# A change to a kernel

A Trainium2 kernel in raw Bass. Each change is traced through the code before it is run; then its result is given, and at the end why.

## The inputs

From the reference program:

~~~python
kernel_name = 'mk_adaln_d2_jaxref_r8_d8c63c'
~~~

The reference program's inputs, by name, type and shape:

~~~text
L0_attn_x: float32 [16, 256, 128]
L0_attn_Wattn: float32 [128, 384]
L0_attn_battn: float32 [384]
L0_attn_Wproj: float32 [128, 128]
L0_attn_bproj: float32 [128]
L0_attn_embk: float32 [128, 8]
L0_attn_embv: float32 [128, 8]
L0_ffn_gate_w: float32 [128, 8]
L0_ffn_c_fc: float32 [8, 128, 512]
L0_ffn_fc_bias: float32 [8, 1, 512]
L0_ffn_c_proj: float32 [8, 512, 128]
L0_ffn_proj_bias: float32 [8, 1, 128]
L0_c: float32 [16, 128]
L0_wmod: float32 [128, 768]
L1_attn_wq: float32 [128, 128]
L1_attn_bq: float32 [128]
L1_attn_wk: float32 [128, 128]
L1_attn_bk: float32 [128]
L1_attn_wv: float32 [128, 128]
L1_attn_bv: float32 [128]
L1_attn_wo: float32 [128, 128]
L1_attn_bo: float32 [128]
L1_attn_wi1: float32 [64, 128]
L1_attn_bi1: float32 [64]
L1_attn_wi2: float32 [1, 64]
L1_attn_bi2: float32 [1]
L1_ffn_Wr: float32 [128, 8]
L1_ffn_br: float32 [8]
L1_ffn_Wi: float32 [8, 128, 512]
L1_ffn_bi: float32 [8, 512]
L1_ffn_Wg: float32 [8, 128, 512]
L1_ffn_bg: float32 [8, 512]
L1_ffn_Wo: float32 [8, 512, 128]
L1_ffn_bo: float32 [8, 128]
L1_ffn_gamma: float32 [8, 128]
L1_ffn_beta: float32 [8, 128]
L1_c: float32 [16, 128]
L1_wmod: float32 [128, 768]
~~~

## The kernel

This version passes the check below. Parts that the changes do not touch are left out, as marked.

~~~python
from contextlib import ExitStack
import concourse.bass as bass
from concourse import mybir
ALU = mybir.AluOpType
ACT = mybir.ActivationFunctionType
AX = mybir.AxisListType
F32 = mybir.dt.float32
I32 = mybir.dt.int32
U32 = mybir.dt.uint32
BF16 = mybir.dt.bfloat16
P = 128
B, T, C, H = 16, 256, 128, 16
HD = C // H
NTOK = B * T
NT = NTOK // P
# ... lines 16 to 25 left out
E = 8
def view(ap, offset, dims):
    return bass.AP(ap.tensor, ap.offset + offset, [list(ap.ap[0])] + dims)
def wait(eng, sem, value):
    if isinstance(value, int) and value <= 0:
        return
    eng.wait_ge(sem, value)
def phase_semaphore(nc, k, name):
    sem = nc.alloc_semaphore(name)
# ... lines 35 to 41 left out
class Chain:
    def __init__(self, eng, sem):
        self.eng, self.sem, self.n = eng, sem, 0
    def __call__(self, ins):
        self.n += 1
        ins.then_inc(self.sem, 1)
        self.eng.wait_ge(self.sem, self.n)
def norm_phase(nc, k, name, layer, which, beside, r=None):
    shift_i, scale_i = 3 * which, 3 * which + 1
    with ExitStack() as ctx:
        def sb(n, s, dt=F32):
            return ctx.enter_context(nc.sbuf_tensor(n + name, s, dt))
        def sem(n):
            return phase_semaphore(nc, k, n + name)
# ... lines 56 to 68 left out
        block = ctx.enter_context(nc.Block())
# ... lines 70 to 138 left out
        def _(act):
            for n in range(NCH + (3 if r else 2)):
# ... lines 141 to 144 left out
                if 1 <= n <= NCH and n % 2 == 0:
# ... lines 146 to 148 left out
                    for j in range(4):
                        t = 4 * c + j
                        m = act.activation(normed[:, c % 3, j * P:(j + 1) * P], ps_in[:, c % 3, j * P:(j + 1) * P], ACT.Identity,
                                           scale=rstd[:, t:t + 1], bias=shift[:, t:t + 1])
                    m.then_inc(norm_act, 1)
                if 2 <= n < NCH + 2:
                    c = n - 2
                    act.wait_ge(back, c + 1)
                    for s in range(CH // T):
                        b = c * (CH // T) + s
                        m = act.activation(k.hT[:, b * T:(b + 1) * T], ps_out[:, c % 2, s * T:(s + 1) * T], ACT.Identity,
                                           scale=k.mod[:, layer, scale_i, b:b + 1], bias=k.mod[:, layer, shift_i, b:b + 1])
# ... lines 161 to 175 left out
def spread(sp, a, b, paced=None):
    for z in range(2):
        for t in range(TB):
            if paced and t % 4 == 0:
                sp.wait_ge(paced, NP * (b - 2) + 2 * z + t // 4 + 1)
            at = 64 * z + HD * t
# ... lines 182 to 193 left out
def open_phase(nc, d, k, a):
    with ExitStack() as ctx:
        def sb(n, s, dt=F32):
            return ctx.enter_context(nc.sbuf_tensor(n, s, dt))
        def sem(n):
            return phase_semaphore(nc, k, n)
# ... lines 200 to 220 left out
        pool_step, dve_step = sem("pool_step0"), sem("dve_step0")
        exp_ready, silu_ready, cond_turned, cond_copied, mod_ready, mod_done = (
            sem(n) for n in ("exp_ready", "silu_ready", "cond_turned", "cond_copied", "mod_ready", "mod_done"))
# ... lines 224 to 229 left out
        block = ctx.enter_context(nc.Block())
# ... lines 231 to 392 left out
        def _(act):
            def modulate(n):
# ... lines 395 to 397 left out
                for s in range(CH // T):
                    b = n * (CH // T) + s
                    m = act.activation(k.hT[:, b * T:(b + 1) * T], ps_h[:, n % 2, s * T:(s + 1) * T], ACT.Identity,
                                       scale=k.mod[:, 0, 1, b:b + 1], bias=k.mod[:, 0, 0, b:b + 1])
# ... lines 402 to 405 left out
            for i in range(NCH + 3):
                if i < NCH:
                    act.wait_ge(var_ready, i + 1)
                    act.activation(std[:, 4 * i:4 * i + 4], moments[:, 4 * i:4 * i + 4, 1], ACT.Sqrt,
                                   bias=k.eps[:, 0:1]).then_inc(std_ready, 1)
                if 1 <= i <= EARLY:
# ... lines 412 to 414 left out
                    for j in range(4):
                        t = 4 * n + j
                        m = act.activation(normed[:, n % 2, j * P:(j + 1) * P], x_rows[:, t, :], ACT.Identity,
                                           scale=rstd[:, t:t + 1], bias=shift[:, t:t + 1])
# ... lines 419 to 500 left out
def rel_attention_phase(nc, k, a):
    with ExitStack() as ctx:
        def sb(n, s, dt=F32):
            return ctx.enter_context(nc.sbuf_tensor(n, s, dt))
        def sem(n):
            return phase_semaphore(nc, k, n)
# ... lines 507 to 525 left out
        block = ctx.enter_context(nc.Block())
# ... lines 527 to 530 left out
        def place(m):
# ... lines 532 to 558 left out
        def _(sp):
            for b in range(2, B):
                if b % 2 == 0:
                    sp.wait_ge(a.q_out[b // 2], 16)
                sp.wait_ge(a.rel_ready, b - 1)
                spread(sp, a, b, score)
# ... lines 565 to 612 left out
        def _(pe):
            def scores(m):
# ... lines 615 to 628 left out
                for s in range(2):
                    for hp in range(2):
                        for i in range(4):
                            for z in range(2):
                                tile = 4 * (2 * j + s) + i
                                near = slice(max(0, TB * tile - NREL), TB * (tile + 1))
                                at = T + TB * z - TB * tile
# ... lines 636 to 772 left out
        def _(act):
# ... lines 774 to 777 left out
            def copy(m):
                j, t = m % NP, turns(m)
                for unit in units(m):
                    act.wait_ge(turned, t + 1)
                    for row, to, n, ch, s in unit:
                        act.activation(probT[to:to + n, store(m, ch), :, (2 * j + s) % 4, :],
                                       ps_t[row:row + n, t % 2, :].rearrange("p (g c) -> p g c", g=GROUPS),
                                       ACT.Copy).then_inc(copied, 1)
                    t += 1
            def copy_rel(m):
                act.wait_ge(rel_done, m + 1)
                wait(act, rel_masked, m - 2)
                act.activation(rel_raw[:, m % 3, :], ps_r[:, 0:T], ACT.Copy).then_inc(rel_copied, 1)
            def gate(b):
                act.wait_ge(projd, b + 1)
                wait(act, added, b - 1)
                act.activation(upd[:, b % 2, :], ps_y[:, 0, :], ACT.Identity, scale=k.mod[:, 0, 2, b:b + 1],
                               bias=a.gate_bias[:, b:b + 1]).then_inc(gated, 1)
# ... lines 796 to 806 left out
KEPT = max(1, int(T * 0.3))
def sparse_loads(sp, d, a):
    def column(name, n):
# ... lines 810 to 813 left out
    sp.dma_start(a.bq[:, :], column("L1_attn_bq", P), allow_slow_non_contiguous=True).then_inc(a.w_in, 16)
    sp.dma_start(a.bo[:, :], column("L1_attn_bo", P), allow_slow_non_contiguous=True).then_inc(a.w_in, 16)
    sp.dma_start(a.bi1[:, :], column("L1_attn_bi1", C // 2), allow_slow_non_contiguous=True).then_inc(a.w_in, 16)
# ... lines 817 to 824 left out
def middle_phase(nc, k, r, a):
    with ExitStack() as ctx:
        def sb(n, s, dt=F32):
            return ctx.enter_context(nc.sbuf_tensor(n, s, dt))
        def sem(n):
            return phase_semaphore(nc, k, n)
# ... lines 831 to 833 left out
        before = sb("before", [P, 2, T])
        got, rows_in = r.got, r.rows_in
        part = sb("part", [P, 3, 4, C])
        both = sb("both", [P, 2, 4, C])
# ... lines 838 to 853 left out
        part_ready, both_ready, combined, added = sem("part_ready"), sem("both_ready"), sem("combined"), sem("added0")
# ... lines 855 to 857 left out
        w_turned, w_copied, wi2_ready, pool_step = sem("w_turned1"), sem("w_copied1"), sem("wi2_ready"), sem("pool_step_m")
        q_ready, kv_ready, hid_ready, imp_ready = sem("q_ready1"), sem("kv_ready1"), sem("hid_ready1"), sem("imp_ready1")
        q_copied, kv_copied, hid_copied, imp_copied = sem("q_copied1"), sem("kv_copied1"), sem("hid_copied1"), sem("imp_copied1")
        col_turned, col_ready, ranked, bq_ready = sem("col_turned"), sem("col_ready"), sem("ranked"), sem("bq_ready")
        block = ctx.enter_context(nc.Block())
# ... lines 863 to 866 left out
        def _(sp):
            for n in range(LEAD, NCH):
                choice_rows(sp, k, r, n)
        @block.gpsimd
        def _(pool):
            step = Chain(pool, pool_step)
            step(pool.memset(before[:, :, :], -TINY))
            step(pool.affine_select(out=before[:, :, :], in_=before[:, :, :], compare_op=ALU.is_gt, fill=0.0, base=0,
                                    pattern=[[P, 2], [-1, T]], channel_multiplier=1))
            step(pool.memset(a.head_mask[:, :], 1.0))
            for p in range(4):
                m = a.head_mask[4 * HD * p:4 * HD * (p + 1), :]
                step(pool.affine_select(out=m, in_=m, compare_op=ALU.is_ge, fill=0.0, base=0,
                                        pattern=[[-HD, 4]], channel_multiplier=1))
                step(pool.affine_select(out=m, in_=m, compare_op=ALU.is_ge, fill=0.0, base=HD - 1,
                                        pattern=[[HD, 4]], channel_multiplier=-1))
            pool.iota(a.places[:, :], [[1, KEPT]], base=0, channel_multiplier=0,
                      allow_small_or_imprecise_dtypes=True).then_inc(const_ready, 1)
        @block.tensor
        def _(pe):
# ... lines 887 to 930 left out
            pe.transpose(ps_kv[:, 0:C // 2], a.wi1_rows[:, :], k.ident[0:C // 2, 0:C // 2]).then_inc(w_turned, 1)
# ... lines 932 to 952 left out
        def _(act):
            def weigh(n):
                act.wait_ge(rows_in[n], 16 * TOPK)
                wait(act, both_ready, 4 * (n - 2))
                for j in range(4):
                    t = 4 * n + j
                    act.activation(part[:, n % 3, j, :], got[:, 0, t, :], ACT.Copy, scale=r.weight[:, t:t + 1]).then_inc(part_ready, 1)
            def deviation(n):
                act.wait_ge(var_ready, n + 1)
                act.activation(std[:, 4 * n:4 * n + 4], moments[:, 4 * n:4 * n + 4, 1], ACT.Sqrt,
                               bias=k.eps[:, 0:1]).then_inc(std_ready, 1)
            def normalize(n):
                act.wait_ge(shift_ready, n + 1)
                wait(act, back, n - 1)
                for j in range(4):
                    t = 4 * n + j
                    m = act.activation(normed[:, n % 2, j * P:(j + 1) * P], ps_in[:, n % 2, j * P:(j + 1) * P], ACT.Identity,
                                       scale=rstd[:, t:t + 1], bias=shift[:, t:t + 1])
                m.then_inc(norm_done, 1)
            def modulate(n):
                act.wait_ge(back, n + 1)
                wait(act, kv_ready, 2 * (n - 1))
                for s in range(CH // T):
                    b = n * (CH // T) + s
                    m = act.activation(hT[:, n % 2, s * T:(s + 1) * T], ps_out[:, s * T:(s + 1) * T], ACT.Identity,
                                       scale=k.mod[:, 1, 1, b:b + 1], bias=k.mod[:, 1, 0, b:b + 1])
                m.then_inc(h_ready, 1)
            def rectify(n):
                act.wait_ge(hid_ready, n + 1)
                wait(act, imp_ready, n - 1)
                act.activation(hid[:, n % 2, :], ps_i[0:C // 2, :], ACT.Relu, bias=a.bi1[:, 0:1]).then_inc(hid_copied, 1)
            def queries(n):
                act.wait_ge(q_ready, n + 1)
                act.activation(a.qT[:, n * CH:(n + 1) * CH], ps_q[:, :], ACT.Identity, scale=QK_SCALE,
                               bias=a.bq[:, 0:1]).then_inc(q_copied, 1)
            def importance(n):
                act.wait_ge(imp_ready, n + 1)
                act.activation(imp_row[:, n * CH:(n + 1) * CH], ps_i[:, :], ACT.Identity, bias=a.bi2[:, 0:1]).then_inc(imp_copied, 1)
            act.wait_ge(w_turned, 1)
            act.activation(w_T[:, :], ps_q[:, 0:3 * C], ACT.Copy).then_inc(w_copied, 1)
            act.activation(a.wo_T[:, :], ps_q[:, 3 * C:4 * C], ACT.Copy).then_inc(w_copied, 1)
            act.activation(wi1_T[:, :], ps_kv[:, 0:C // 2], ACT.Copy).then_inc(w_copied, 1)
# ... lines 995 to 1011 left out
        def _(dve):
# ... lines 1013 to 1030 left out
            def weigh(n):
                wait(dve, combined, n - 1)
                for j in range(4):
                    t = 4 * n + j
                    dve.wait_ge(part_ready, t + 1)
                    dve.scalar_tensor_tensor(out=both[:, n % 2, j, :], in0=got[:, 1, t, :], scalar=r.weight[:, NT + t:NT + t + 1],
                                             in1=part[:, n % 3, j, :], op0=ALU.mult, op1=ALU.add).then_inc(both_ready, 1)
            def invert(n):
                c = slice(4 * n, 4 * n + 4)
                dve.wait_ge(std_ready, n + 1)
                dve.reciprocal(rstd[:, c], std[:, c]).then_inc(rstd_ready, 1)
# ... lines 1042 to 1049 left out
            def rank(n):
# ... lines 1051 to 1055 left out
                wait(dve, ranked, n)
# ... lines 1057 to 1062 left out
                m.then_inc(ranked, 1)
            dve.tensor_scalar(wi2_rep[:, :], k.ones[0:C // 2, :], a.wi2[:, 0:1], None, ALU.mult).then_inc(wi2_ready, 1)
# ... lines 1065 to 1087 left out
def flat_pieces():
    pieces = []
    for h in range(4):
        r = 0
        while r < KEPT:
            c, at = divmod(KEPT * h + r, P)
# ... lines 1094 to 1097 left out
def sparse_attention_phase(nc, k, a):
    with ExitStack() as ctx:
        def sb(n, s, dt=F32):
            return ctx.enter_context(nc.sbuf_tensor(n, s, dt))
        def sem(n):
            return phase_semaphore(nc, k, n)
# ... lines 1104 to 1126 left out
        block = ctx.enter_context(nc.Block())
# ... lines 1128 to 1134 left out
        def _(sp):
            sp.wait_ge(values_clear, 1)
            for b in range(B):
                sp.wait_ge(v_ready, b + 1)
                wait(sp, gated, b - 2)
                for h, r, n, c, at in pieces:
                    sp.dma_start(view(v_flat[at:at + n, b % 3, c, :, :], HD * h, [[4 * HD, 4], [1, HD]]),
                                 view(v_rows[r:r + n, b % 2, :], HD * h, [[4 * HD, 4], [1, HD]])).then_inc(v_in[b % 2], 16)
# ... lines 1143 to 1207 left out
        def _(dve):
            def shift(m):
                s = view(ps_s[:, 0, :], 0, [[CH, 4], [KEPT, 4], [1, KEPT]])
                dve.wait_ge(score, m + 1)
                dve.tensor_reduce(neg_max[:, m % 2, :, :], s, AX.X, ALU.max, negate=True).then_inc(maxed, 1)
# ... lines 1213 to 1216 left out
            def row_sums(m):
                dve.wait_ge(expd, m + 1)
                dve.tensor_reduce(row_sum[:, m // 2 % 2, m % 2, :], prob[:, m % 2, :, :, :].rearrange("p g h r -> p (g h) r"),
                                  AX.X, ALU.add).then_inc(summed, 1)
            def invert(b):
                dve.wait_ge(summed, 2 * (b + 1))
                dve.reciprocal(row_inv[:, b % 2, :, :], row_sum[:, b % 2, :, :]).then_inc(inv_ready, 1)
# ... lines 1224 to 1237 left out
        def _(act):
            def split_values(b):
# ... lines 1240 to 1242 left out
                act.activation(k_rows[:, b % 2, :], ps_g[:, k_at:k_at + KEPT], ACT.Copy).then_inc(k_copied, 1)
                if b >= 2:
                    act.wait_ge(v_in[b % 2], 16 * len(pieces) * (b // 2))
                act.activation(v_rows[:, b % 2, :], ps_g[0:KEPT, v_at:v_at + C], ACT.Copy).then_inc(v_ready, 1)
# ... lines 1247 to 1250 left out
            def copy(m):
                b, u = m // 2, m % 2
                for c in range(CHUNKS):
                    t, n = CHUNKS * m + c, flat_rows(c)
                    act.wait_ge(turned, t + 1)
                    act.activation(probT[0:n, b % 2, c, :, u * P:(u + 1) * P],
                                   ps_t[0:n, t % 2, :].rearrange("p (g q) -> p g q", g=4), ACT.Copy).then_inc(copied, 1)
            def copy_inv(b):
                act.wait_ge(y_done, b + 1)
                act.activation(inv_y[:, :], ps_y[:, 1, :], ACT.Copy).then_inc(inv_copied, 1)
            def gate(b):
                act.wait_ge(projd, b + 1)
                wait(act, added, b - 1)
                act.activation(upd[:, b % 2, :], ps_y[:, 0, :], ACT.Identity, scale=k.mod[:, 1, 2, b:b + 1],
                               bias=a.gate_bias[:, b:b + 1]).then_inc(gated, 1)
# ... lines 1266 to 1315 left out
TOPK = 2
FF = 4 * C
FK = FF // P
# ... lines 1319 to 1321 left out
SC = NTOK * TOPK // P + E - 1
PAIR_TILES = (SC - E) // 2
XTILES = PAIR_TILES + SC - 2 * PAIR_TILES
# ... lines 1325 to 1328 left out
KT = TOPK * NT
def route_tables(nc, k, r, name, gate_w, gate_b, weights):
    r.w_in, r.const_ready, pool_step = (phase_semaphore(nc, k, n + name) for n in ("w_in", "const_ready", "pool_step"))
    r.rows_act, r.rows_dve, r.h_stored = (phase_semaphore(nc, k, n + name) for n in ("rows_act", "rows_dve", "h_stored"))
    r.tables_in = phase_semaphore(nc, k, "tables_in" + name)
    r.loads = 16 if gate_b is None else 32
    def beside(block):
        @block.sync
        def _(sp):
            sp.dma_start(r.w[:, :], gate_w).then_inc(r.w_in, 16)
            if gate_b is not None:
                sp.dma_start(r.bias[:, :], bass.AP(gate_b.tensor, 0, [[0, P], [1, E]])).then_inc(r.w_in, 16)
            for f, (_, b) in enumerate(weights.fc):
                for g in range(FK):
                    sp.dma_start(r.fc_biases[:, :, f, g], b[:, g * P:(g + 1) * P].rearrange("e p -> p e"),
                                 allow_slow_non_contiguous=True).then_inc(r.tables_in, 16)
            for i, t in enumerate(weights.rows):
                sp.dma_start(r.out_rows[:, i, :, :], bass.AP(t.tensor, 0, [[0, P], [1, E * C]])).then_inc(r.tables_in, 16)
            for n in range(NCH):
                sp.wait_ge(r.rows_act, n + 1)
                sp.wait_ge(r.rows_dve, n + 1)
                sp.dma_start(k.h_dram.rearrange("(n p) c -> p n c", p=P)[:, 4 * n:4 * n + 4, :],
                             r.rows[:, 4 * n:4 * n + 4, 0:C]).then_inc(r.h_stored, 16)
        @block.gpsimd
        def _(pool):
            step = Chain(pool, pool_step)
            def count(out, pattern, base=0, channel_multiplier=0):
                step(pool.iota(out, pattern, base=base, channel_multiplier=channel_multiplier,
                               allow_small_or_imprecise_dtypes=True))
            step(pool.memset(r.later[:, :], 0.0))
            step(pool.affine_select(out=r.later[:, :], in_=r.later[:, :], compare_op=ALU.is_gt, fill=-1.0, base=0,
                                    pattern=[[1, P]], channel_multiplier=-1))
            count(r.prio[:, :], [[-1, E]], base=E)
# ... lines 1362 to 1374 stand in the diff
            return ctx.enter_context(nc.sbuf_tensor(n + name, s, dt))
        def sem(n):
            return phase_semaphore(nc, k, n + name)
        logit = r.rows[:, :, C:C + E]
        hit = sb("hit", [P, TOPK, NT, E])
        eq = sb("eq", [P, NT, E])
        top = sb("top", [P, TOPK, NT])
        best = sb("best", [P, NT])
        gap = sb("gap", [P, NT])
# ... lines 1384 to 1390 stand in the diff
        past, past_odd = sb("past", [P, E]), sb("past_odd", [P, E])
        bound, top_half = sb("bound", [P, E]), sb("top_half", [P, 1])
        start, last = sb("start", [P, E]), sb("last", [P, E])
        late = sb("late", [P, KT, E])
        past_all = sb("past_all", [P, XTILES])
        more = sb("more", [P, E, MAXH])
# ... lines 1397 to 1417 stand in the diff
            sp.wait_ge(r.h_stored, 16 * NCH)
        @block.tensor
        def _(pe):
            pe.wait_ge(r.const_ready, 1)
            pe.wait_ge(hit_ready, 1)
            h = hit[:, :, :, :].rearrange("p c t e -> p (c t e)")
            pe.matmul(ps[:, 0, :], later[:, :], h, start=True, stop=False)
            pe.wait_ge(upto_ready, 1)
# ... lines 1426 to 1450 stand in the diff
            def over_e(v, n=NT):
                return view(v, 0, [[1, n], [0, E]])
            def for_all(v, n=NT):
                return view(v, 0, [[0, n], [1, E]])
            dve.wait_ge(r.rows_act, NCH)
            dve.wait_ge(r.const_ready, 1)
            dve.wait_ge(r.w_in, r.loads)
            if biased:
                step(dve.tensor_tensor(logit[:, :, :], logit[:, :, :], for_all(bias[:, :]), ALU.add))
            for c in range(TOPK):
                step(dve.tensor_reduce(top[:, c, :], logit[:, :, :], AX.X, ALU.max))
                step(dve.tensor_tensor(eq[:, :, :], logit[:, :, :], over_e(top[:, c, :]), ALU.is_equal))
                step(dve.tensor_tensor(eq[:, :, :], eq[:, :, :], for_all(prio[:, :]), ALU.mult))
                step(dve.tensor_reduce(best[:, :], eq[:, :, :], AX.X, ALU.max))
                step(dve.tensor_tensor(hit[:, c, :, :], eq[:, :, :], over_e(best[:, :]), ALU.is_equal))
                if c == 0:
                    step(dve.scalar_tensor_tensor(out=logit[:, :, :], in0=hit[:, 0, :, :], scalar=NEG, in1=logit[:, :, :],
                                                  op0=ALU.mult, op1=ALU.add))
            dve.tensor_tensor(gap[:, :], top[:, 1, :], top[:, 0, :], ALU.subtract).then_inc(gap_ready, 1)
            dve.sem_inc(hit_ready, 1)
            hits = hit[:, :, :, :].rearrange("p c t e -> p (c t) e")
            for e in range(E):
                m = dve.tensor_tensor_scan(view(upto[:, :, :], e, [[E, KT]]), k.ones[:, 0:KT],
# ... lines 1474 to 1479 stand in the diff
            step(dve.tensor_copy(pairs_i[:, :], need[:, :]))
            step(dve.tensor_scalar(odd_i[:, :], pairs_i[:, :], 1, None, ALU.bitwise_and))
            step(dve.tensor_copy(odd[:, :], odd_i[:, :]))
            step(dve.tensor_tensor(pairs[:, :], need[:, :], odd[:, :], ALU.subtract))
            step(dve.tensor_tensor_scan(past[:, :], k.ones[:, 0:E], pairs[:, :], 0.0, ALU.mult, ALU.add))
# ... lines 1485 to 1490 stand in the diff
            step(dve.tensor_tensor(last[:, :], past_odd[:, :], odd[:, :], ALU.subtract))
# ... lines 1492 to 1503 stand in the diff
            step(dve.tensor_copy(slot_i[:, :], slot[:, :]))
# ... lines 1505 to 1535 stand in the diff
            step(dve.tensor_scalar(r.token[:, :], token_f[:, :], 0.0, None, ALU.max))
            step(dve.scalar_tensor_tensor(out=free[:, :], in0=owner[:, :], scalar=0.0, in1=slot_id[:, :],
                                          op0=ALU.is_equal, op1=ALU.mult))
            step(dve.scalar_tensor_tensor(out=r.dest[:, :], in0=owner[:, :], scalar=-1.0, in1=free[:, :],
                                          op0=ALU.add, op1=ALU.add))
UNROLL = 4
LEAD = 2
def choice_rows(sp, k, r, n):
    for c in range(TOPK):
        first = c * NT + 4 * n
        sp.dma_start(r.got[:, c, 4 * n:4 * n + 4, :],
                     k.y_dram.rearrange("(n p) c -> p n c", p=P)[:, first:first + 4, :]).then_inc(r.rows_in[n], 16)
def expert_phase(nc, k, r, name, weights, gated, ahead):
# ... lines 1549 to 1551 left out
    with ExitStack() as ctx:
        def sb(n, s, dt=F32):
            return ctx.enter_context(nc.sbuf_tensor(n + name, s, dt))
        def sem(n):
            return phase_semaphore(nc, k, n + name)
# ... lines 1557 to 1583 left out
        block = ctx.enter_context(nc.Block())
        def exists(j):
            return 0 <= j < XTILES
        def count(j):
            return j // UNROLL + 1
        def moved(j):
            return sum(halves(i) for i in range(j % UNROLL, j + 1, UNROLL)) if j >= 0 else 0
        @block.sync
        def _(sp):
            if gated:
                sp.wait_ge(halved, 1)
            else:
                sp.wait_ge(tables_in, 16 * (nf * FK + nr))
            for j in range(XTILES):
                s = j % UNROLL
                wait(sp, out_ready, j - UNROLL + 1)
                e = sp.value_load(r.expert[0:1, j:j + 1], min_val=0, max_val=E - 1)
                for f, (w, _) in enumerate(weights.fc):
                    sp.dma_start(fc[:, s, f, :], w[bass.ds(e, 1), :, :].rearrange("o p f -> (o p) f")).then_inc(w_in[s], 16)
                sp.dma_start(proj[:, s, :, :], weights.proj[bass.ds(e, 1), :, :].rearrange("o (f p) c -> p (o f) c", p=P)).then_inc(w_in[s], 16)
                sp.dma_start(fc_bias[:, s, :], fc_biases[:, bass.ds(e, 1), :, :]).then_inc(w_in[s], 16)
            if ahead:
                ahead(sp)
            for i in range(UNROLL):
                sp.wait_ge(stored[i], 16 * moved(XTILES - 1 - (XTILES - 1 - i) % UNROLL))
            for n in range(LEAD):
                choice_rows(sp, k, r, n)
        @block.tensor
        def _(pe):
            def first_layer(n):
                slot, w = n % UNROLL, P * halves(n)
                pe.wait_ge(w_in[slot], 16 * nw * count(n))
# ... lines 1616 to 1647 left out
        def _(act):
            for n in range(-1, XTILES + 1):
                if exists(n):
                    slot, w = n % UNROLL, P * halves(n)
                    for g in range(2):
                        for l in range(nf):
                            act.wait_ge(fc_ready, 2 * nf * n + g * nf + l + 1)
                            wait(act, out_ready, n - 1)
                            out = (act1, act2)[l]
                            for f in (2 * g, 2 * g + 1):
                                m = act.activation(out[:, slot % 2, f, 0:w], ps_h[:, l, g, f % 2, 0:w],
                                                   ACT.Tanh if l else ACT.Gelu, scale=0.5 if l else 1.0,
                                                   bias=fc_bias[:, slot, l * FK + f:l * FK + f + 1])
                            m.then_inc(act_ready, 1)
                n = n + 1
                if exists(n):
                    act.wait_ge(x_turned, n + 1)
                    wait(act, fc_ready, 2 * nf * (n - 1))
                    act.activation(x_T[:, n % 2, 0:P * halves(n)], ps_x[:, 0:P * halves(n)], ACT.Copy).then_inc(x_copied, 1)
# ... lines 1667 to 1771 left out
def final_phase(nc, d, k, r):
    with ExitStack() as ctx:
        def sb(n, s, dt=F32):
            return ctx.enter_context(nc.sbuf_tensor(n, s, dt))
        def sem(n):
            return phase_semaphore(nc, k, n)
        got, rows_in = r.got, r.rows_in
        part = sb("part_f", [P, 3, 4, C])
        both = sb("both_f", [P, 2, 4, C])
# ... lines 1781 to 1783 left out
        part_ready, both_ready, combined, added = sem("part_ready_f"), sem("both_ready_f"), sem("combined_f"), sem("added_f")
        turned, copied, stored = sem("turned_f"), sem("copied_f"), sem("stored_f")
        block = ctx.enter_context(nc.Block())
# ... lines 1787 to 1789 left out
        def _(pe):
            def combine(n):
                pe.wait_ge(both_ready, 4 * (n + 1))
                wait(pe, added, n - 1)
                for j in range(4):
                    m = pe.transpose(ps_c[:, n % 2, j * P:(j + 1) * P], both[:, n % 2, j, :], k.ident[:, :])
                m.then_inc(combined, 1)
            def to_rows(n):
                pe.wait_ge(added, n + 1)
                wait(pe, copied, n - 1)
                for j in range(4):
                    t = 4 * n + j
                    m = pe.transpose(ps_r[:, n % 2, j * P:(j + 1) * P], k.xT[:, t * P:(t + 1) * P], k.ident[:, :])
                m.then_inc(turned, 1)
            for i in range(NCH + 1):
                if chunk(i):
                    combine(i)
                if chunk(i - 1):
                    to_rows(i - 1)
        @block.scalar
        def _(act):
            def weigh(n):
                act.wait_ge(rows_in[n], 16 * TOPK)
                wait(act, both_ready, 4 * (n - 2))
                for j in range(4):
                    t = 4 * n + j
                    act.activation(part[:, n % 3, j, :], got[:, 0, t, :], ACT.Copy, scale=r.weight[:, t:t + 1]).then_inc(part_ready, 1)
            for i in range(NCH + 2):
                if chunk(i):
                    weigh(i)
                if chunk(i - 2):
                    act.wait_ge(turned, i - 1)
                    act.activation(rows[:, i - 2, :], ps_r[:, i % 2, :], ACT.Copy).then_inc(copied, 1)
        @block.vector
        def _(dve):
            def weigh(n):
                wait(dve, combined, n - 1)
                for j in range(4):
                    t = 4 * n + j
                    dve.wait_ge(part_ready, t + 1)
                    dve.scalar_tensor_tensor(out=both[:, n % 2, j, :], in0=got[:, 1, t, :], scalar=r.weight[:, NT + t:NT + t + 1],
# ... lines 1831 to 1845 left out
        def _(sp):
            for n in range(LEAD, NCH):
                choice_rows(sp, k, r, n)
            out = d["out"].rearrange("(n p) c -> p n c", p=P)
            for n in range(NCH):
                sp.wait_ge(copied, n + 1)
                sp.dma_start(out[:, 4 * n:4 * n + 4, :], rows[:, n, :].rearrange("p (j c) -> p j c", j=4)).then_inc(stored, 16)
            sp.wait_ge(stored, 16 * NCH)
def experts(nc, d, k, name, layer, gate_w, gate_b, capacity, weights, gated, ahead, then):
    with ExitStack() as ctx:
        def sb(n, s, dt=F32):
            return ctx.enter_context(nc.sbuf_tensor(n + name, s, dt))
        r = Place()
        r.weight, r.expert = sb("weight", [P, KT]), sb("expert", [P, XTILES], I32)
# ... lines 1860 to 1872 stand in the diff
            route_phase(nc, k, r, name, gate_b is not None, capacity)
        r.got = sb("got", [P, TOPK, NT, C])
        r.rows_in = [phase_semaphore(nc, k, f"rows_in{n}_" + name) for n in range(NCH)]
        expert_phase(nc, k, r, "_x" + name, weights, gated, ahead)
        then(r)
def layer0_experts(nc, d, k, ahead, then):
    w = Place()
    w.fc = [(d["L0_ffn_c_fc"], d["L0_ffn_fc_bias"].rearrange("e o f -> (e o) f"))]
    w.proj = d["L0_ffn_c_proj"]
    w.rows = [d["L0_ffn_proj_bias"]]
    experts(nc, d, k, "_m0", 0, d["L0_ffn_gate_w"], None, CAPACITY, w, False, ahead, then)
def layers_between(nc, d, k):
    with ExitStack() as ctx:
        def sb(n, s, dt=F32):
            return ctx.enter_context(nc.sbuf_tensor(n, s, dt))
        a = Place()
        a.qT, a.kv = sb("qT1", [P, NTOK]), sb("kv1", [P, NT, 2 * C])
        a.wo_T, a.bo, a.gate_bias = sb("wo_T", [P, C]), sb("bo1", [P, 1]), sb("gate_bias1", [P, B])
        a.rank, a.places = sb("rank", [P, NT]), sb("places", [P, KEPT])
        a.head_mask = sb("head_mask1", [P, 4])
        with ExitStack() as early:
            def tb(n, s):
                return early.enter_context(nc.sbuf_tensor(n, s, F32))
            a.w_rows = tb("w_rows1", [P, 4, C])
            a.wi1_rows, a.wi2, a.bi2 = tb("wi1_rows", [C // 2, C]), tb("wi2", [C // 2, 1]), tb("bi2", [P, 1])
            a.bq, a.bi1, a.bkv = tb("bq1", [P, 1]), tb("bi1", [C // 2, 1]), tb("bkv1", [P, 2 * C])
            clear_semaphores(nc, k)
            a.w_in = phase_semaphore(nc, k, "w_in1")
# ... lines 1901 to 1917 left out
def build(nc, d):
    with ExitStack() as ctx:
        def sb(n, s, dt=F32):
            return ctx.enter_context(nc.sbuf_tensor(n, s, dt))
        k = Place()
        k.semaphores = []
        k.ident, k.ones, k.eps = sb("ident", [P, P]), sb("ones", [P, P]), sb("eps", [P, 1])
# ... lines 1925 to 1927 left out
        k.y_dram = nc.dram_tensor("y_dram", (TOPK * NTOK + SC * P, C), F32, kind="Internal").ap()
# ... lines 1929 to 1931 left out
def layer0_attention(nc, d, k):
    with ExitStack() as ctx:
        def sb(n, s, dt=F32):
            return ctx.enter_context(nc.sbuf_tensor(n, s, dt))
# ... lines 1936 to 1955 left out
        with ExitStack() as early:
            def tb(n, s):
                return early.enter_context(nc.sbuf_tensor(n, s, F32))
# ... lines 1959 to 1984 left out
~~~

## The check

Each version is built for the chip and then run in the instruction-level simulator with its race detector on. The run must end, and the outputs must be finite and agree with the reference within bounds. A version can fail by a data race, a semaphore race, a deadlock, NaN or inf, wrong values, a read of memory that it has not written, or a refusal by the build. The simulator fills memory that was never written with NaN and refuses most reads of bytes that still belong to an earlier tile.

## Change 1, to the kernel above

~~~diff
--- before.py
+++ after.py
@@ -1362,13 +1362,15 @@
             count(r.steps[:, :, :], [[0, E], [P, MAXH]])
             count(r.lane[:, :], [[1, P]])
             count(r.column[:, :], [[1, SC]])
-            count(r.choice_id[:, :], [[P, KT]], base=1, channel_multiplier=1)
+            count(r.choice[:, :], [[1, KT]])
+            count(r.token_part[:, :], [[0, 1]], base=1, channel_multiplier=1)
             count(r.slot_id[:, :], [[P, SC]], base=TOPK * NTOK + 1, channel_multiplier=1)
             count(r.tile_no[:, 0:PAIR_TILES, :], [[2, PAIR_TILES], [0, E]])
             count(r.tile_no[:, PAIR_TILES:XTILES, :], [[1, XTILES - PAIR_TILES], [0, E]], base=2 * PAIR_TILES)
             pool.sem_inc(r.const_ready, 1)
     return beside
 GROUP = 8
+ACT_LANES = (2, 5)
 def route_phase(nc, k, r, name, biased, capacity):
     with ExitStack() as ctx:
         def sb(n, s, dt=F32):
@@ -1384,7 +1386,7 @@
         upto = sb("upto", [P, KT, E])
         rank = sb("rank_e", [P, KT, E])
         ranked = sb("ranked_e", [P, KT, E])
-        keep = sb("keep", [P, KT])
+        keep, rank_rows = sb("keep", [P, KT]), sb("rank_rows", [P, KT, E])
         need = sb("need", [P, E])
         pairs_i, odd_i = sb("pairs_i", [P, E], I32), sb("odd_i", [P, E], I32)
         pairs, odd = sb("pairs", [P, E]), sb("odd", [P, E])
@@ -1397,21 +1399,25 @@
         slot = sb("slot_f", [P, KT])
         tile_e = sb("tile_e", [P, XTILES])
         slot_i, part_i = sb("slot_i", [P, KT], I32), sb("part_i", [P, 2, KT], I32)
-        part_f = sb("part_f", [P, 2, KT])
-        lane_hit = sb("lane_hit", [P, 2, GROUP, P])
-        column_eq = sb("column_eq", [P, 2, GROUP, SC])
-        column_hit = sb("column_hit", [P, 2 * GROUP, SC])
-        owner_T = sb("owner_T", [SC, P])
+        reached = sb("reached", [P, XTILES, E])
+        neg_part, lane_off = sb("neg_part", [P, KT]), sb("lane_off", [P, GROUP, P])
+        part_f = sb("part_f", [P, 2, KT], BF16)
+        lane_hit = sb("lane_hit", [P, 4, GROUP, P], BF16)
+        column_eq = sb("column_eq", [P, 2, GROUP, SC], BF16)
+        column_hit = sb("column_hit", [P, 2, GROUP, 2, SC], BF16)
         owner = sb("owner", [P, SC])
         token_f, second, free = sb("token_f", [P, SC]), sb("second", [P, SC]), sb("free", [P, SC])
         ps = ctx.enter_context(nc.psum_tensor("ps_route" + name, [P, 3, CH], F32))
         bias, prio, later, steps, tile_no = r.bias, r.prio, r.later, r.steps, r.tile_no
-        lane, column, choice_id, slot_id = r.lane, r.column, r.choice_id, r.slot_id
+        lane, column, choice, slot_id = r.lane, r.column, r.choice, r.slot_id
         dve_step = sem("dve_step")
         gap_ready, exp_ready, hit_ready, upto_ready = sem("gap_ready"), sem("exp_ready"), sem("hit_ready"), sem("upto_ready")
         total_ready, rank_ready = sem("total_ready"), sem("rank_ready")
-        lane_ready, eq_ready, column_ready, placed = sem("lane_ready"), sem("eq_ready"), sem("column_ready"), sem("placed")
-        owner_copied, owner_turned = sem("owner_copied"), sem("owner_turned")
+        lane_dve, lane_act, eq_ready, placed = sem("lane_dve"), sem("lane_act"), sem("eq_ready"), sem("placed")
+        token_column, choice_column = sem("token_column"), sem("choice_column")
+        neg_ready, lane_off_ready, place_read = sem("neg_ready"), sem("lane_off_ready"), sem("place_read")
+        past_ready, part_ready, place_copied, weight_ready, pool_step = (
+            sem(n) for n in ("past_ready", "part_ready", "place_copied", "weight_ready", "pool_step_r"))
         block = ctx.enter_context(nc.Block())
         @block.sync
         def _(sp):
@@ -1426,25 +1432,80 @@
             pe.matmul(ps[:, 1, 0:E], k.ones[:, :], upto[:, KT - 1, :], start=True, stop=True).then_inc(total_ready, 1)
             pe.matmul(ps[:, 0, :], k.ones[:, :], upto[:, :, :].rearrange("p n e -> p (n e)"), start=False, stop=True).then_inc(rank_ready, 1)
             for n in range(KT):
+                g = n // GROUP
                 if n % GROUP == 0:
-                    pe.wait_ge(lane_ready, n // GROUP + 1)
-                pe.wait_ge(column_ready, n + 1)
-                pe.matmul(ps[0:SC, 2, 0:P], column_hit[:, n % (2 * GROUP), :], lane_hit[:, n // GROUP % 2, n % GROUP, :],
-                          start=n == 0, stop=n == KT - 1).then_inc(placed, 1)
-            pe.wait_ge(owner_copied, 1)
-            pe.transpose(ps[:, 0, 0:SC], owner_T[:, :], k.ident[0:SC, 0:SC]).then_inc(owner_turned, 1)
+                    if g in ACT_LANES:
+                        pe.wait_ge(lane_act, ACT_LANES.index(g) + 1)
+                    else:
+                        pe.wait_ge(lane_dve, g + 1 - sum(p < g for p in ACT_LANES))
+                    pe.wait_ge(token_column, g + 1)
+                    pe.wait_ge(choice_column, g + 1)
+                x = pe.matmul(ps[:, 2, 0:2 * SC], lane_hit[:, g % 4, n % GROUP, :],
+                              column_hit[:, g % 2, n % GROUP, :, :].rearrange("p a c -> p (a c)"), start=n == 0, stop=n == KT - 1)
+                if n % GROUP == GROUP - 1:
+                    x.then_inc(placed, 1)
+        @block.gpsimd
+        def _(pool):
+            step = Chain(pool, pool_step)
+            def choices(g):
+                pool.wait_ge(eq_ready, g + 1)
+                wait(pool, placed, g - 1)
+                pool.tensor_tensor(column_hit[:, g % 2, :, 1, :], column_eq[:, g % 2, :, :],
+                                   view(choice[:, :], GROUP * g, [[1, GROUP], [0, SC]]), ALU.mult).then_inc(choice_column, 1)
+            at = tile_no[:, :, :]
+            pool.wait_ge(past_ready, 1)
+            step(pool.tensor_scalar(past_all[:, :], view(at, 0, [[E, XTILES]]), top_half[:, 0:1], -float(E), ALU.is_ge, ALU.mult))
+            step(pool.tensor_tensor(reached[:, :, :], at, view(past[:, :], 0, [[0, XTILES], [1, E]]), ALU.subtract))
+            step(pool.tensor_scalar(reached[:, :, :], reached[:, :, :], 0.0, None, ALU.is_ge))
+            step(pool.tensor_tensor(at, at, view(past_odd[:, :], 0, [[0, XTILES], [1, E]]), ALU.subtract))
+            step(pool.tensor_scalar(at, at, 0.0, None, ALU.is_ge))
+            step(pool.tensor_tensor(at, at, reached[:, :, :], ALU.add))
+            w = E // 2
+            while w:
+                step(pool.tensor_tensor(view(at, 0, [[E, XTILES], [1, w]]), view(at, 0, [[E, XTILES], [1, w]]),
+                                        view(at, w, [[E, XTILES], [1, w]]), ALU.add))
+                w //= 2
+            step(pool.tensor_tensor(tile_e[:, :], view(at, 0, [[E, XTILES]]), past_all[:, :], ALU.add))
+            step(pool.tensor_scalar(r.expert[:, :], tile_e[:, :], float(E - 1), None, ALU.min))
+            pool.wait_ge(part_ready, 1)
+            for g in range(KT // GROUP):
+                choices(g)
+            if capacity is not None:
+                pool.wait_ge(place_copied, 1)
+                hits = hit[:, :, :, :].rearrange("p c t e -> p (c t) e")
+                step(pool.tensor_tensor(rank_rows[:, :, :], rank_rows[:, :, :], hits, ALU.mult))
+                w = E // 2
+                while w:
+                    step(pool.tensor_tensor(rank_rows[:, :, 0:w], rank_rows[:, :, 0:w], rank_rows[:, :, w:2 * w], ALU.add))
+                    w //= 2
+                step(pool.tensor_scalar(keep[:, :], view(rank_rows[:, 0, :], 0, [[E, KT]]), float(capacity), None, ALU.is_lt))
+                pool.wait_ge(weight_ready, 1)
+                step(pool.tensor_tensor(r.weight[:, :], r.weight[:, :], keep[:, :], ALU.mult))
         @block.scalar
         def _(act):
             act.wait_ge(gap_ready, 1)
             act.activation(gap[:, :], gap[:, :], ACT.Exp).then_inc(exp_ready, 1)
-            for n in range(KT):
-                if n % GROUP == 0:
-                    act.wait_ge(eq_ready, n // GROUP + 1)
-                wait(act, placed, n - 2 * GROUP + 1)
-                act.activation(column_hit[:, n % (2 * GROUP), :], column_eq[:, n // GROUP % 2, n % GROUP, :], ACT.Copy,
-                               scale=choice_id[:, n:n + 1]).then_inc(column_ready, 1)
-            act.wait_ge(placed, KT)
-            act.activation(owner_T[:, :], ps[0:SC, 2, 0:P], ACT.Copy).then_inc(owner_copied, 1)
+            if capacity is not None:
+                act.wait_ge(place_read, 1)
+                act.activation(rank_rows[:, :, :].rearrange("p n e -> p (n e)"), ps[:, 0, :], ACT.Copy).then_inc(place_copied, 1)
+            def lanes(g):
+                if g == ACT_LANES[0]:
+                    act.wait_ge(neg_ready, 1)
+                for i in range(GROUP):
+                    x = act.activation(lane_off[:, i, :], lane[:, :], ACT.Square, bias=neg_part[:, GROUP * g + i:GROUP * g + i + 1])
+                x.then_inc(lane_off_ready, 1)
+                act.wait_ge(lane_off_ready, ACT_LANES.index(g) + 1)
+                wait(act, placed, g - 3)
+                act.activation(lane_hit[:, g % 4, :, :], lane_off[:, :, :], ACT.Relu, scale=-1.0, bias=k.ones[:, 0:1]).then_inc(lane_act, 1)
+            for g in range(KT // GROUP):
+                act.wait_ge(eq_ready, g + 1)
+                wait(act, placed, g - 1)
+                act.activation(column_hit[:, g % 2, :, 0, :], column_eq[:, g % 2, :, :], ACT.Copy,
+                               scale=r.token_part[:, 0:1]).then_inc(token_column, 1)
+                if g == 0:
+                    lanes(ACT_LANES[0])
+                elif g + 1 == ACT_LANES[1] - 1:
+                    lanes(ACT_LANES[1])
         @block.vector
         def _(dve):
             step = Chain(dve, dve_step)
@@ -1474,6 +1535,11 @@
                                            view(hits, e, [[E, KT]]), 0.0, ALU.mult, ALU.add)
             m.then_inc(upto_ready, 1)
             place = ps[:, 0, :].rearrange("p (n e) -> p n e", e=E)
+            dve.wait_ge(exp_ready, 1)
+            step(dve.tensor_scalar(best[:, :], gap[:, :], 1.0, None, ALU.add))
+            step(dve.reciprocal(r.weight[:, 0:NT], best[:, :]))
+            step(dve.tensor_tensor(r.weight[:, NT:KT], r.weight[:, 0:NT], gap[:, :], ALU.mult))
+            dve.sem_inc(weight_ready, 1)
             dve.wait_ge(total_ready, 1)
             step(dve.tensor_tensor(more[:, :, :], view(ps[:, 1, 0:E], 0, [[1, E], [0, MAXH]]), steps[:, :, :], ALU.is_gt))
             step(dve.tensor_reduce(need[:, :], more[:, :, :], AX.X, ALU.add))
@@ -1485,6 +1551,7 @@
             step(dve.tensor_tensor_scan(past_odd[:, :], k.ones[:, 0:E], odd[:, :], 0.0, ALU.mult, ALU.add))
             step(dve.tensor_scalar(top_half[:, :], past[:, E - 1:E], float(2 * PAIR_TILES), None, ALU.max))
             step(dve.tensor_scalar(past_odd[:, :], past_odd[:, :], top_half[:, 0:1], None, ALU.add))
+            dve.sem_inc(past_ready, 1)
             step(dve.tensor_scalar(bound[:, :], pairs[:, :], float(P), None, ALU.mult))
             step(dve.tensor_tensor(start[:, :], past[:, :], pairs[:, :], ALU.subtract))
             step(dve.tensor_scalar(start[:, :], start[:, :], float(P), None, ALU.mult))
@@ -1492,12 +1559,11 @@
             step(dve.tensor_tensor(last[:, :], last[:, :], past[:, :], ALU.subtract))
             step(dve.tensor_scalar(last[:, :], last[:, :], float(P), None, ALU.mult))
             dve.wait_ge(rank_ready, 1)
-            if capacity is not None:
-                step(dve.tensor_tensor(ranked[:, :, :], place, hits, ALU.mult))
-                step(dve.tensor_reduce(keep[:, :], ranked[:, :, :], AX.X, ALU.add))
             step(dve.tensor_tensor(late[:, :, :], place, for_all(bound[:, :], KT), ALU.is_ge))
             step(dve.tensor_tensor(late[:, :, :], late[:, :, :], for_all(last[:, :], KT), ALU.mult))
             step(dve.tensor_tensor(rank[:, :, :], place, for_all(start[:, :], KT), ALU.add))
+            if capacity is not None:
+                dve.sem_inc(place_read, 1)
             step(dve.tensor_tensor(rank[:, :, :], rank[:, :, :], late[:, :, :], ALU.add))
             step(dve.tensor_tensor(ranked[:, :, :], rank[:, :, :], hits, ALU.mult))
             step(dve.tensor_reduce(slot[:, :], ranked[:, :, :], AX.X, ALU.add))
@@ -1505,31 +1571,21 @@
             step(dve.tensor_scalar(part_i[:, 0, :], slot_i[:, :], P.bit_length() - 1, None, ALU.logical_shift_right))
             step(dve.tensor_scalar(part_i[:, 1, :], slot_i[:, :], P - 1, None, ALU.bitwise_and))
             step(dve.tensor_copy(part_f[:, :, :], part_i[:, :, :]))
+            dve.sem_inc(part_ready, 1)
+            dve.tensor_scalar(neg_part[:, :], part_i[:, 1, :], -1.0, None, ALU.mult).then_inc(neg_ready, 1)
             for g in range(KT // GROUP):
-                wait(dve, column_ready, GROUP * (g - 1))
+                wait(dve, token_column, g - 1)
+                wait(dve, choice_column, g - 1)
                 dve.tensor_tensor(column_eq[:, g % 2, :, :], view(column[:, :], 0, [[0, GROUP], [1, SC]]),
                                   view(part_f[:, 0, :], GROUP * g, [[1, GROUP], [0, SC]]), ALU.is_equal).then_inc(eq_ready, 1)
-                wait(dve, placed, GROUP * (g - 1))
-                dve.tensor_tensor(lane_hit[:, g % 2, :, :], view(lane[:, :], 0, [[0, GROUP], [1, P]]),
-                                  view(part_f[:, 1, :], GROUP * g, [[1, GROUP], [0, P]]), ALU.is_equal).then_inc(lane_ready, 1)
-            at = tile_no[:, :, :]
-            reached = view(late[:, 0, :], 0, [[E, XTILES], [1, E]])
-            step(dve.tensor_scalar(past_all[:, :], view(at, 0, [[E, XTILES]]), top_half[:, 0:1], -float(E), ALU.is_ge, ALU.mult))
-            step(dve.tensor_tensor(reached, at, for_all(past[:, :], XTILES), ALU.is_ge))
-            step(dve.tensor_tensor(at, at, for_all(past_odd[:, :], XTILES), ALU.is_ge))
-            step(dve.tensor_tensor(at, at, reached, ALU.add))
-            step(dve.tensor_reduce(tile_e[:, :], at, AX.X, ALU.add))
-            step(dve.tensor_tensor(tile_e[:, :], tile_e[:, :], past_all[:, :], ALU.add))
-            step(dve.tensor_scalar(r.expert[:, :], tile_e[:, :], float(E - 1), None, ALU.min))
-            dve.wait_ge(exp_ready, 1)
-            step(dve.tensor_scalar(best[:, :], gap[:, :], 1.0, None, ALU.add))
-            step(dve.reciprocal(r.weight[:, 0:NT], best[:, :]))
-            step(dve.tensor_tensor(r.weight[:, NT:KT], r.weight[:, 0:NT], gap[:, :], ALU.mult))
-            if capacity is not None:
-                step(dve.scalar_tensor_tensor(out=r.weight[:, :], in0=keep[:, :], scalar=float(capacity), in1=r.weight[:, :],
-                                              op0=ALU.is_lt, op1=ALU.mult))
-            dve.wait_ge(owner_turned, 1)
-            step(dve.tensor_copy(owner[:, :], ps[:, 0, 0:SC]))
+                if g not in ACT_LANES:
+                    wait(dve, placed, g - 3)
+                    dve.tensor_tensor(lane_hit[:, g % 4, :, :], view(lane[:, :], 0, [[0, GROUP], [1, P]]),
+                                      view(part_f[:, 1, :], GROUP * g, [[1, GROUP], [0, P]]), ALU.is_equal).then_inc(lane_dve, 1)
+            dve.wait_ge(placed, KT // GROUP)
+            step(dve.tensor_copy(second[:, :], ps[:, 2, 0:SC]))
+            step(dve.scalar_tensor_tensor(out=owner[:, :], in0=ps[:, 2, SC:2 * SC], scalar=float(P), in1=second[:, :],
+                                          op0=ALU.mult, op1=ALU.add))
             step(dve.tensor_scalar(second[:, :], owner[:, :], float(NTOK), float(-NTOK), ALU.is_gt, ALU.mult))
             step(dve.scalar_tensor_tensor(out=token_f[:, :], in0=owner[:, :], scalar=-1.0, in1=second[:, :],
                                           op0=ALU.add, op1=ALU.add))
@@ -1860,13 +1916,13 @@
         r.token, r.dest = sb("token", [P, SC], I32), sb("dest", [P, SC], I32)
         r.fc_biases, r.out_rows = sb("fc_biases", [P, E, len(weights.fc), FK]), sb("out_rows", [P, len(weights.rows), E, C])
         with ExitStack() as early:
-            def tb(n, s):
-                return early.enter_context(nc.sbuf_tensor(n + name, s, F32))
+            def tb(n, s, dt=F32):
+                return early.enter_context(nc.sbuf_tensor(n + name, s, dt))
             k.hT = tb("hT", [P, NTOK])
             r.w, r.bias, r.prio, r.later = tb("gate_w", [P, E]), tb("gate_b", [P, E]), tb("prio", [P, E]), tb("earlier", [P, P])
             r.steps, r.tile_no = tb("steps", [P, E, MAXH]), tb("tile_no", [P, XTILES, E])
-            r.lane, r.column = tb("lane", [P, P]), tb("column", [P, SC])
-            r.choice_id = tb("choice_id", [P, KT])
+            r.lane, r.column = tb("lane", [P, P], BF16), tb("column", [P, SC], BF16)
+            r.choice, r.token_part = tb("choice", [P, KT], BF16), tb("token_part", [P, 1])
             r.slot_id = tb("slot_id", [P, SC])
             r.rows = tb("h_rows", [P, NT, C + E])
             norm_phase(nc, k, "_n" + name, layer, 1, route_tables(nc, k, r, name, gate_w, gate_b, weights), r)
~~~

### Trace

1. The hunks, in order.
- Tables: `choice_id` is replaced by `r.choice` (0..63) and `r.token_part` (p+1); `ACT_LANES = (2, 5)` is added.
- Buffers: new `rank_rows`, `reached`, `neg_part`, `lane_off`; `part_f`, `lane_hit` (4 slots), `column_eq`, `column_hit` ([P,2,GROUP,2,SC]) become BF16; `owner_T` goes; new semaphores.
- PE: the placement matmul writes `ps[:, 2, 0:2*SC]`; `placed` counts groups; the transpose goes.
- New Pool block: expert table, `choices(g)`, capacity mask.
- ACT: copy of `ps[:, 0, :]`, `lanes(g)`, token columns.
- DVE: weights move earlier; `past_ready`, `place_read`, `part_ready`, `neg_ready`; group loop; `owner` from bank 2.
- `experts`: `tb` takes a dtype; `lane`, `column`, `choice` are BF16.

2. Numbers. NT = 32, KT = 64, SC = 64 + 7 = 71, groups 0..7, PAIR_TILES = 31, XTILES = 31 + 71 − 62 = 40. The matmul output is 142 fp32 columns, inside bank 2. `ps[:, 0, :]` reshapes to KT·E = 512 columns, one bank.

3. Values of `owner`. The old id was 1 + p + 128·n. The new left half sums `column_eq`·(p+1), the right half `column_eq`·n, and `owner = right·128 + left` gives the same id. In BF16, lanes 0..127, columns 0..70, choices 0..63 and p+1 ≤ 128 are all exact. With `lane_hit` as lhsT, the output is [lane, (a c)], so no transpose is needed; `a = 0` lands in columns 0:71, the half copied to `second`. ACT lanes compute Relu(1 − (lane − part)²), which is 1 at equality and 0 at any integer distance of 1 or more. The arithmetic matches.

4. PE waits. `lane_dve` targets for g = 0, 1, 3, 4, 6, 7 are 1, 2, 3, 4, 5, 6, and DVE increments six times in that order. `lane_act` targets are 1 (g = 2) and 2 (g = 5). `token_column` and `choice_column` reach g+1 once per group. `placed` sits on the last matmul of each group; matmuls complete in program order, as the Trainium skill's "TensorE: Matmul & The Clock Gate" states, so it covers all eight.

5. Slot reuse. `column_hit[:, g%2]`: ACT and Pool each wait `placed ≥ g−1`, group g−2 consumed, and write disjoint halves `a = 0` and `a = 1`. `column_eq[:, g%2]`: DVE waits both column counters ≥ g−1, the two readers of g−2. `lane_hit[:, g%4]`: g = 4 waits `placed ≥ 1`, g = 7 waits 4, ACT at g = 5 waits 2; each is group g−4 finished.

6. Does ACT's order deadlock? `lanes(2)` follows g = 0, and `lanes(5)` follows g = 3 (g+1 == 4). `lanes(2)` needs `neg_ready`, issued before DVE's loop. `lanes(5)` needs `placed ≥ 2`, already required by ACT's g = 3 wait. DVE at g = 7 needs columns ≥ 6 and `placed ≥ 4`; PE group 3 needs only work issued earlier. Pool needs `past_ready`, then `part_ready`, both on DVE's straight line. No cycle forms.

7. `lane_off` reuse. The Relu of `lanes(2)` reads it; the Squares of `lanes(5)` overwrite it. Between them ACT at loop g = 3 waits `placed ≥ 2` only, which covers groups 0 and 1; PE's wait on `lane_act ≥ 1` belongs to group 2. `wait(act, placed, 2)` inside `lanes(5)` stands after the Squares and adds nothing. Does `eq_ready ≥ 4` carry it? DVE at g = 3 waited on `token_column ≥ 2`, the increment of ACT's g = 1 copy, which ACT issued after the Relu. That increment belongs to a later instruction on a queue that the Trainium skill's "PSUM — Partial Sum Buffer" calls strict FIFO, and three ACT copies stand between the read and the overwrite. The order rests on same-engine completion of a later instruction, not on the Relu's own increment. Inside one `lanes` call, the Relu waits `lane_off_ready`, carried by the last Square.

8. `sem_inc` signals. `weight_ready`, `past_ready`, `place_read` and `part_ready` each follow a `step`, whose `wait_ge` on `dve_step` holds the sequencer until that instruction completes; the increments are therefore true completion signals.

9. Bank 0. ACT copies `ps[:, 0, :]` after `place_read`. DVE's reads of `place` are the `late` compare and the `rank` add, both stepped before `place_read`. The removed `tensor_copy(owner, ps[:, 0, 0:SC])` and transpose were the only later users. PE's write is covered through `rank_ready`, which DVE waited on first. Bank 2 is read by DVE alone, after `placed ≥ 8`, one PSUM input per instruction.

10. Pool reads. `past`, `past_odd`, `top_half` are final at `past_ready`; DVE only reads `past` and `past_odd` afterwards. `tile_no` was written before `const_ready`, which DVE waited on ahead of `past_ready`. The halving w = 4, 2, 1 sums eight entries into column 0, reading and writing disjoint columns apart from the in-place operand. Subtract followed by `is_ge 0` equals the old compare. `rank_rows` comes after `place_copied`; `hit` is ordered through `part_ready`. `r.weight` is multiplied after `weight_ready`; place·hits summed over e is the old `keep`, and `is_lt capacity` the old mask. `r.choice` and `token_part` are ordered through `eq_ready`, downstream of DVE's `const_ready` wait.

11. Moved weights on DVE. `best` is overwritten after its last stepped read; `gap` is read after `exp_ready`. The scans before it are unstepped but touch `upto` and `hit` only. `neg_part` reads `part_i`, stepped before. `second` is written, read and rewritten in stepped order. The waits removed with the old ACT and PE blocks guarded buffers that no longer exist in that form.

12. Legality. No Pool operand lies in PSUM. Pool uses `is_ge` and `is_lt` only in `tensor_scalar` and mult, add, subtract in `tensor_tensor`, with an I32 output for `r.expert` and BF16 `iota` outputs under `allow_small_or_imprecise_dtypes`. The Trainium skill does not say which ALU ops or output dtypes Pool's forms accept, so a refusal here stays possible but is not shown. Both matmul operands are BF16 with fp32 PSUM output; biases and scales are fp32 [P,1].

13. Space per partition. `lane_hit` stays 8192 B; `column_hit` stays 4544 B; `column_eq` falls 2272 B. New: `lane_off` 4096, `rank_rows` 2048, `reached` 1280, `neg_part` 256. Net growth is under 5 KiB; the total cannot be formed from the printed lines. The semaphore allocator, lines 35 to 41, is left out.

14. Weighing. Values, counts and cross-engine edges close. The riskiest new access is the overwrite of `lane_off` in `lanes(5)` against the earlier Relu, closed by `act.wait_ge(eq_ready, g + 1)` at g = 3 through DVE's `wait(dve, token_column, g - 1)`, provided later completion on ACT covers the earlier read. Behind it rank a build refusal of a Pool form or of BF16 use. The forecast is that the version passes.

Verdict before the run: it passes the check (chance of passing: 66 in 100).

### Result

The version passed the check. It also gave the right result on a Trainium2 chip.

## Why change 1 passed

A near version failed with a data race:

~~~text
PsumBankConflict: PSUM bank conflict (core 0): DVE READ(ps_route_m0) and the earlier Activation READ(ps_route_m0) both use PSUM bank 0, partitions 0-31, and nothing orders them: the earlier instruction is Activation instruction #456 and engine DVE is only synchronized with Activation instructions through #455.
Prior Instruction I-10516 : ACT Activation wait:S[rank_ready_m0]>=1 out=[dt.float32@rank_rows_m0_set:[[512, 128], [1, 512]]] in=[dt.float32@ps_route_m0_set:[[1536, 128], [1, 512]], 0, 1, 0] func=ActivationFunctionType.Copy  update:S[place_copied_m0]++1
[cut]
~~~

From that version to this one:

~~~diff
--- before.py
+++ after.py
@@ -1416,5 +1416,5 @@
         lane_dve, lane_act, eq_ready, placed = sem("lane_dve"), sem("lane_act"), sem("eq_ready"), sem("placed")
         token_column, choice_column = sem("token_column"), sem("choice_column")
-        neg_ready, lane_off_ready = sem("neg_ready"), sem("lane_off_ready")
+        neg_ready, lane_off_ready, place_read = sem("neg_ready"), sem("lane_off_ready"), sem("place_read")
         past_ready, part_ready, place_copied, weight_ready, pool_step = (
             sem(n) for n in ("past_ready", "part_ready", "place_copied", "weight_ready", "pool_step_r"))
@@ -1487,5 +1487,5 @@
             act.activation(gap[:, :], gap[:, :], ACT.Exp).then_inc(exp_ready, 1)
             if capacity is not None:
-                act.wait_ge(rank_ready, 1)
+                act.wait_ge(place_read, 1)
                 act.activation(rank_rows[:, :, :].rearrange("p n e -> p (n e)"), ps[:, 0, :], ACT.Copy).then_inc(place_copied, 1)
             def lanes(g):
@@ -1563,4 +1563,6 @@
             step(dve.tensor_tensor(late[:, :, :], late[:, :, :], for_all(last[:, :], KT), ALU.mult))
             step(dve.tensor_tensor(rank[:, :, :], place, for_all(start[:, :], KT), ALU.add))
+            if capacity is not None:
+                dve.sem_inc(place_read, 1)
             step(dve.tensor_tensor(rank[:, :, :], rank[:, :, :], late[:, :, :], ALU.add))
             step(dve.tensor_tensor(ranked[:, :, :], rank[:, :, :], hits, ALU.mult))
~~~

The place most easily broken is bank 0 of `ps`. The change adds a second reading engine there: ACT copies `ps[:, 0, :]` into `rank_rows`, while DVE reads the same bank as `place` in the `late` compare and the `rank` add. The Trainium skill's "PSUM — Partial Sum Buffer" states the rule: two engines on one bank and quadrant at once collide, reads against reads included, and colliding readers mostly get wrong data. The message applies the same rule.

In the near version ACT waited `act.wait_ge(rank_ready, 1)`, the semaphore DVE also waits on. That orders both readers after PE's write but not against each other. The message shows the ACT Copy `I-10516` with `wait:S[rank_ready_m0]>=1`; the DVE reader is cut, likely the `late` compare, DVE's first read of `place`. The near version on a chip: not run.

Here ACT waits `act.wait_ge(place_read, 1)`. `dve.sem_inc(place_read, 1)` follows the stepped `rank` add, and `Chain` waits on `dve_step` for that instruction's completion, so both DVE reads are finished. DVE's later PSUM reads are in bank 2. Before the change, DVE was the only engine reading bank 0 in this phase.

The trace in hindsight. The forecast was right. Step 9, with step 8, decided it: both reads of `place` finish before `place_read`. It did not state the read-against-read bank rule, and step 14 ranked `lane_off` above bank 0.

Step 11 is false twice. "touch `upto` and `hit` only": the scans also read `k.ones[:, 0:KT]`. "guarded buffers that no longer exist in that form": `act.wait_ge(placed, KT)` guarded bank 2 of the unchanged `ps`, now covered by `dve.wait_ge(placed, KT // GROUP)`.

Step 12's "biases and scales are fp32 [P,1]" is false of `scale=-1.0` in `lanes`, which is an immediate. The result settles step 12's doubt on Pool forms and BF16, and step 13's space. The checker accepted step 7's `lane_off` order. Step 2's bank width rested on left-out `CH`; the message's 1536 gives 3 × 512.

To carry over. When a read of a PSUM tile moves to a second engine, list every other engine's access to that bank, reads included, and check that the new reader waits on their completion, or they on its, and not only on the matmul that wrote it.
